# A change to a kernel

A Trainium2 kernel in raw Bass. Each change is traced through the code before it is run; then its result is given, and at the end why.

## The inputs

From the reference program:

~~~python
kernel_name = 'mk_flamingo_gated_d2_seqx_r4_45bed9'
~~~

The reference program's inputs, by name, type and shape:

~~~text
x: float32 [2, 512, 256]
ctx_1024: float32 [2, 1024, 256]
g_xattn: float32 [2]
g_ffn: float32 [2]
L0_xattn_cos: float32 [1024, 32]
L0_xattn_sin: float32 [1024, 32]
L0_xattn_ln_lat_g: float32 [256]
L0_xattn_ln_lat_b: float32 [256]
L0_xattn_ln_ctx_g: float32 [256]
L0_xattn_ln_ctx_b: float32 [256]
L0_xattn_Wq: float32 [256, 1024]
L0_xattn_Wkv: float32 [256, 2048]
L0_xattn_Wo: float32 [1024, 256]
L0_xattn_bo: float32 [256]
L0_ffn_wq: float32 [256, 256]
L0_ffn_wk: float32 [256, 256]
L0_ffn_wv: float32 [256, 256]
L0_ffn_wo: float32 [256, 256]
L0_ffn_w_router: float32 [256, 8]
L0_ffn_wg: float32 [8, 256, 704]
L0_ffn_wu: float32 [8, 256, 704]
L0_ffn_wd: float32 [8, 704, 256]
L0_ffn_g1: float32 [256]
L0_ffn_g2: float32 [256]
L1_xattn_Wq: float32 [256, 256]
L1_xattn_bq: float32 [256]
L1_xattn_Wk: float32 [256, 256]
L1_xattn_bk: float32 [256]
L1_xattn_Wv: float32 [256, 256]
L1_xattn_bv: float32 [256]
L1_ffn_wg: float32 [256, 8]
L1_ffn_W: float32 [8, 256, 256]
L1_ffn_b: float32 [8, 256]
~~~

## The kernel

This version passes the check below. Parts that the changes do not touch are left out, as marked.

~~~python
import concourse.bass as bass
from concourse import mybir
from contextlib import ExitStack
FP32 = mybir.dt.float32
F32R = mybir.dt.float32r
BF16 = mybir.dt.bfloat16
U32 = mybir.dt.uint32
ALU = mybir.AluOpType
ACT = mybir.ActivationFunctionType
AX = mybir.AxisListType
P = 128
BATCH, SEQ, CTX, DIM = 2, 512, 1024, 256
TOK = BATCH * SEQ
CTOK = BATCH * CTX
NT, NCT = TOK // P, CTOK // P
KC = DIM // P
HALF = 512
LAT_HEADS, LAT_D = 16, 64
PAIRS = LAT_HEADS // 2
CLIP = 11.0
GROUPS, GH, HD = 4, 4, 16
HPAD = 32
# ... lines 23 to 38 left out
        self.ident = self.const[:, C_IDENT:C_IDENT + P]
        self.ident_bf, self.causq_bf = self.const_bf[:, 0, :], self.const_bf[:, 1, :]
        self.causk_bf, self.ones_bf = self.const_bf[:, 2, :], self.const_bf[:, 3, :]
    def sem(self, name):
        self.sems.append(self.nc.alloc_semaphore(name=name))
        return self.sems[-1]
# ... lines 45 to 48 left out
def wait(eng, sem, value):
    if not isinstance(value, int) or value > 0:
        eng.wait_ge(sem, value)
# ... lines 52 to 87 left out
def norm_stage(nc, core, tag, src, n, norms, gain, bias, hi, lo, keep=None, dram=None):
    with ExitStack() as ctx:
        def sb(name, shape, dt=FP32):
            return ctx.enter_context(nc.sbuf_tensor(f"{tag}_{name}", shape, dt))
# ... lines 92 to 97 left out
        banks = [ctx.enter_context(nc.psum_tensor(f"{tag}_bank{i}", [P, HALF], FP32)) for i in range(2)]
        loaded, stats_done, aggr_done = core.sem(f"{tag}_loaded"), core.sem(f"{tag}_stats"), core.sem(f"{tag}_aggr")
        sq_done, var_ready, std_ready = core.sem(f"{tag}_sq"), core.sem(f"{tag}_var"), core.sem(f"{tag}_std")
        rstd_done, normed, turned = core.sem(f"{tag}_rstd"), core.sem(f"{tag}_normed"), core.sem(f"{tag}_turned")
        evacuated, hi_done, lo_done = core.sem(f"{tag}_evac"), core.sem(f"{tag}_hi"), core.sem(f"{tag}_lo")
        blocks = [(q, c) for q in range(n // 4) for c in range(KC)]
        K = len(norms)
        with nc.Block() as block:
# ... lines 106 to 157 left out
            def _(act):
# ... lines 159 to 161 left out
                for j, (q, c) in enumerate(blocks):
# ... lines 163 to 165 left out
                    scale = gain[:, c:c + 1] if gain is not None else 1.0
                    off = bias[:, c:c + 1] if bias is not None else 0.0
                    nc.scalar.activation(whole[:, j % 2, :], banks[j % 2][:, :], ACT.Identity, bias=off,
                                         scale=scale).then_inc(evacuated, 1)
def latent_stage(nc, core, lat, cn, w_dram, rope_dram, attn):
# ... lines 171 to 174 left out
    with ExitStack() as ctx:
        def sb(name, shape, dt=FP32):
            return ctx.enter_context(nc.sbuf_tensor(f"lat_{name}", shape, dt))
        def ps(name, shape):
            return ctx.enter_context(nc.psum_tensor(f"lat_{name}", shape, FP32))
# ... lines 180 to 190 left out
        inv = sb("inv", [P, 2, P])
        scores = [ps(f"scores{i}", [P, 2, HALF]) for i in range(2)]
        outs, proj, turn = ps("outs", [P, HALF]), ps("proj", [P, HALF]), ps("turn", [P, HALF])
# ... lines 194 to 201 left out
        def pairs(eng, first, pair, end, looped=PAIRS - 2):
# ... lines 203 to 210 left out
        with nc.Block() as block:
# ... lines 212 to 220 left out
            def _(pool):
                def split(p, k):
                    pool.wait_ge(s["w_hi"], p + 1)
                    nc.gpsimd.tensor_tensor(w[k][1][:, :, :], w_raw[:, :, :], w[k][0][:, :, :].bitcast(FP32),
                                            ALU.subtract).then_inc(s["w_lo"], 1)
                def add_up(p, n):
# ... lines 227 to 234 left out
                    first = probs[:, (n - 1) % 4, :, :] if c == 1 else acc[:, :, :]
                    nc.gpsimd.tensor_tensor(acc[:, :, :], first, probs[:, n % 4, :, :], ALU.add).then_inc(s["summed"], 1)
                def first():
# ... lines 238 to 246 left out
            def _(pe):
                def score(p, k, n):
                    if n == 0:
                        wait(pe, s["kt_made"], p * 4 + 4)
                        wait(pe, s["qt_made"], p * 2 + 2)
                    wait(pe, s["exped"], p * STEPS + (n - 1))
                    b, c = divmod(n, STEPS // 2)
                    for h in range(2):
                        rows, ks = slice(64 * h, 64 * h + 64), slice(b * CTX + c * P, b * CTX + (c + 1) * P)
                        qs = slice(b * SEQ, (b + 1) * SEQ)
                        last = products(nc, scores[n % 2][:, h, :], [x[rows, ks] for x in kt[k]],
                                        [x[rows, qs] for x in qt[k]], True, True)
                    last.then_inc(s["scored"], 1)
# ... lines 260 to 301 left out
                def spread_sums(p, b):
                    if b:
                        wait(pe, s["bc_done"], p * 2 + 1)
                    elif not isinstance(p, int) or p < PAIRS - 1:
                        wait(pe, s["kt_made"], p * 4 + 8)
                    else:
                        wait(pe, s["bc_done"], p * 2)
                    wait(pe, s["summed"], p * (2 * SUMS) + (b + 1) * SUMS)
                    for h in range(2):
                        last = nc.tensor.matmul(turn[64 * h:64 * h + 64, :], ones, acc[:, h, :], start=True, stop=True, skip_group_check=True)
                    last.then_inc(s["bc_full"], 1)
                def first():
# ... lines 314 to 320 left out
                def pair(p, k):
                    ahead = not (isinstance(p, int) and p == PAIRS - 1)
# ... lines 323 to 342 left out
            def _(act):
                def weights_hi(p, k):
                    wait(act, s["w_loaded"], p * 16 + 16)
                    wait(act, s["q_full"], p * 2 - 2)
                    nc.scalar.copy(w[k][0][:, :, :], w_raw[:, :, :]).then_inc(s["w_hi"], 1)
                def exp(p, n):
# ... lines 349 to 351 left out
                    nc.scalar.activation(probs[:, n % 4, :, :], scores[n % 2][:, :, :], ACT.Exp,
                                         scale=LAT_D ** -0.5).then_inc(s["exped"], 1)
# ... lines 354 to 359 left out
                def raw_out(p, b):
                    wait(act, s["pv_done"], p * STEPS + 8 * (b + 1))
                    nc.scalar.copy(attn[:, bass.ts(p, 1), b * SEQ:(b + 1) * SEQ], outs[:, :].unsqueeze(1)).then_inc(s["raw_done"], 1)
                def first():
# ... lines 364 to 367 left out
                def pair(p, k):
                    ahead = not (isinstance(p, int) and p == PAIRS - 1)
# ... lines 370 to 383 left out
            def _(dve):
# ... lines 385 to 388 left out
                def rotate(p, j):
# ... lines 390 to 403 left out
                    nc.vector.tensor_tensor(keys[:, j, :, :], rot_a[:, :, :], rot_b[:, :, :], ALU.add).then_inc(s["keys_made"], 1)
                def split_keys(p, k, i):
                    cols = slice(i * HALF, (i + 1) * HALF)
                    wait(dve, s["turned"], p * 4 + (i + 1))
# ... lines 408 to 418 left out
                def normalise(p, b, q):
                    cols = slice(q * P, (q + 1) * P)
                    wait(dve, s["bc_full"], p * 2 + (b + 1))
                    if q == 0:
                        wait(dve, s["raw_done"], p * 2 + (b + 1))
                    nc.vector.reciprocal(inv[:, q % 2, :], turn[:, cols]).then_inc(s["inv_q"], 1)
                    wait(dve, s["inv_q"], p * 8 + (4 * b + q + 1))
                    part = attn[:, bass.ts(p, 1), b * SEQ + q * P:b * SEQ + (q + 1) * P]
# ... lines 427 to 429 left out
                def first():
                    dve.wait_ge(s["rope_made"], 32)
                    nc.vector.tensor_scalar(rope[:, :, 1, :], rope[:, :, 2, :], -1.0, None, ALU.mult).then_inc(s["negsin"], 1)
# ... lines 433 to 439 left out
                def pair(p, k):
                    ahead = not (isinstance(p, int) and p == PAIRS - 1)
# ... lines 442 to 457 left out
def add_projected(nc, core, tag, attn, w_dram, n_chunks, base, out, bias_dram=None, gate=None):
    with ExitStack() as ctx:
# ... lines 460 to 462 left out
        banks = [ctx.enter_context(nc.psum_tensor(f"{tag}_bank{i}", [P, DIM], FP32)) for i in range(2)]
        w_loaded, full, biased, added = (core.sem(f"{tag}_{n}") for n in ("w_loaded", "full", "biased", "added"))
        with nc.Block() as block:
# ... lines 466 to 471 left out
            def _(pe):
                pe.wait_ge(w_loaded, 32 if bias_dram is not None else 16)
                for t in range(NT):
                    if t >= 2:
                        pe.wait_ge(biased if bias_dram is not None else added, t - 1)
# ... lines 477 to 481 left out
            def _(dve):
                if bias_dram is not None:
                    dve.wait_ge(w_loaded, 32)
                for t in range(NT):
                    dve.wait_ge(full, t + 1)
                    if bias_dram is None:
                        nc.vector.tensor_tensor(out[:, t, :], banks[t % 2][:, :], base[:, t, :], ALU.add).then_inc(added, 1)
                    else:
                        nc.vector.tensor_tensor(tmp[:, t, :], banks[t % 2][:, :], bias[:, :], ALU.add).then_inc(biased, 1)
                        dve.wait_ge(biased, t + 1)
                        nc.vector.scalar_tensor_tensor(out[:, t, :], tmp[:, t, :], gate, base[:, t, :],
                                                       ALU.mult, ALU.add).then_inc(added, 1)
                dve.wait_ge(added, NT)
def values_stage(nc, core, tag, src, w, n, out, bias=None):
    with ExitStack() as ctx:
        banks = [ctx.enter_context(nc.psum_tensor(f"{tag}_bank{i}", [P, 2, DIM], FP32)) for i in range(2)]
        bias_sb = ctx.enter_context(nc.sbuf_tensor(f"{tag}_bias", [P, DIM], FP32))
        full, copied, bias_loaded = core.sem(f"{tag}_full"), core.sem(f"{tag}_copied"), core.sem(f"{tag}_bias")
        with nc.Block() as block:
# ... lines 501 to 505 left out
            def _(pe):
                for j in range(n // 2):
                    wait(pe, copied, j - 1)
                    for i in range(2):
                        rows = slice((2 * j + i) * P, (2 * j + i + 1) * P)
                        for c in range(KC):
                            last = products(nc, banks[j % 2][:, i, :], [x[:, c, rows] for x in src],
# ... lines 513 to 515 left out
            def _(dve):
                if bias is not None:
                    dve.wait_ge(bias_loaded, 16)
                for j in range(n // 2):
                    dve.wait_ge(full, j + 1)
                    dst = out[:, 2 * j:2 * j + 2, :]
                    if bias is not None:
                        op = nc.vector.tensor_tensor(dst, banks[j % 2][:, :, :], bias_sb[:, :].unsqueeze(1).to_broadcast([P, 2, DIM]), ALU.add)
                    else:
                        op = nc.vector.tensor_copy(dst, banks[j % 2][:, :, :])
                    op.then_inc(copied, 1)
                dve.wait_ge(copied, n // 2)
def small_attention(nc, core, tag, qsrc, ksrc, v_all, w_dram, causal, attn, rope_dram=None, cols_dram=None):
    C = ksrc[0].shape[2] // P // BATCH
    KB = C * P // HALF
    S = 2 * C
    M = (NT // BATCH) * GH
    rotary = rope_dram is not None
    NB = KB + 1
    if rotary:
        PIECES = [(0, 0), (0, P), (1, 2 * P), (1, 3 * P)]
        NW = 4 * P
    else:
        PIECES = [(0, 0)] + [(j + 1, P) for j in range(KB)]
# ... lines 540 to 548 stand in the diff
            return ctx.enter_context(nc.sbuf_tensor(f"{tag}_{name}", shape, dt))
        def ps(name, shape):
            return ctx.enter_context(nc.psum_tensor(f"{tag}_{name}", shape, FP32))
        w_raw = sb("w_raw", [P, KC, NW])
        w = [sb(f"w{x}", [P, KC, NW], F32R) for x in ("hi", "lo")]
        cols = sb("cols", [P, GROUPS, 2])
        group_cols = sb("group_cols", [P, 1, 2])
        rope = sb("rope", [P, 2, HALF])
        rot = sb("rot", [P, 2, HALF])
        whole = sb("whole", [P, BATCH, NB, HALF])
        kt = [[sb(f"kt{k}{x}", [P, C * P], F32R) for x in ("hi", "lo")] for k in range(2)]
        q_hi, q_lo, q_low = sb("q_hi", [P, HALF], F32R), sb("q_lo", [P, HALF]), sb("q_low", [P, HALF])
        qm = [[sb(f"qm{k}{x}", [P, GH, HALF], F32R) for x in ("hi", "lo")] for k in range(2)]
# ... lines 562 to 575 stand in the diff
        class Unit:
            def __init__(self, g, b):
                self.g, self.b = g, b
                self.first, self.last = isinstance(g, int) and (g, b) == (0, 0), isinstance(g, int) and (g, b) == (GROUPS - 1, 1)
            def count(self, per, more=0):
                return self.g * (2 * per) + (self.b * per + more)
            def next(self):
                return Unit(self.g, 1) if self.b == 0 else Unit(self.g + 1, 0)
            def after_next(self):
                return Unit(self.g + 1, self.b)
            def projects(self):
                return not (isinstance(self.g, int) and self.g == GROUPS - 1)
            def before(self):
                return Unit(self.g, 0) if self.b == 1 else Unit(self.g - 1, 1)
        def units(eng, first, unit, end):
            first(Unit(0, 0))
            for b in range(BATCH):
                unit(Unit(0, b))
            with eng.Fori(1, GROUPS - 1) as g:
                for b in range(BATCH):
                    unit(Unit(g, b))
            for b in range(BATCH):
                unit(Unit(GROUPS - 1, b))
            end(Unit(GROUPS - 1, 1))
        with nc.Block() as block:
            @block.sync
            def _(sp):
                sp.dma_start(w_raw[:, :, :], w_dram[0]).then_inc(s["w_loaded"], 16)
                sp.dma_start(cols[:, :, :], cols_dram).then_inc(s["tables"], 16)
                if rotary:
                    sp.dma_start(rope[:, :, :], rope_dram).then_inc(s["tables"], 16)
                for g in range(1, GROUPS):
                    sp.wait_ge(s["w_lo"], g)
                    sp.dma_start(w_raw[:, :, :], w_dram[g]).then_inc(s["w_loaded"], 16)
            @block.gpsimd
            def _(pool):
                def split_weights(g):
                    wait(pool, s["w_hi"], g + 1)
                    nc.gpsimd.tensor_tensor(w[1][:, :, :], w_raw[:, :, :], w[0][:, :, :].bitcast(FP32), ALU.subtract).then_inc(s["w_lo"], 1)
                def add_rotated(u):
                    for j in range(NB):
                        wait(pool, s["proj_out"], u.count(NPJ, 2 * j + 2))
                        wait(pool, s["lo_done"], u.count(NB, j + 1 - 2 * NB))
                        nc.gpsimd.tensor_tensor(whole[:, u.b, j, :], rot[:, 0, :], rot[:, 1, :], ALU.add).then_inc(s["whole_done"], 1)
                def low_parts(u):
                    for j in range(NB):
                        wait(pool, s["hi_done"], u.count(NB, j + 1))
                        hi = q_hi[:, :] if j == 0 else kt[u.b][0][:, (j - 1) * HALF:j * HALF]
                        lo = q_lo[:, :] if j == 0 else kt[u.b][1][:, (j - 1) * HALF:j * HALF]
                        if j == 0:
# ... lines 626 to 632 stand in the diff
                    nc.gpsimd.memset(buf[:, :, :, HD:HPAD], 0.0).then_inc(s["preset"], 1)
                pool.wait_ge(s["preset"], 3)
                for buf in vals:
                    nc.gpsimd.memset(buf[:, :, :, HD:HD + 1], 1.0).then_inc(s["preset"], 1)
# ... lines 637 to 665 stand in the diff
                    for c in range(KC):
                        last = products(nc, work[:, :], [x[:, c, col:col + P] for x in w],
                                        [x[:, c, n0:n0 + HALF] for x in src], c == 0, c == KC - 1)
                    last.then_inc(s["proj_full"], 1)
                def score_max(u, x):
                    m, j = divmod(x, KB)
                    tq, h = divmod(m, GH)
# ... lines 673 to 679 stand in the diff
                                            kt[u.b][0][:, j * HALF:j * HALF + keys], start=True, stop=not causal, skip_group_check=True)
                    if causal:
# ... lines 682 to 690 stand in the diff
                def score(u, n, between=lambda: None):
                    c, hp = divmod(n, 2)
                    if n == 0:
                        wait(pe, s["qm_lo"], u.count(1, 1))
                        wait(pe, s["lo_done"], u.count(NB, NB))
                    wait(pe, s["exped"], u.count(S, n - 1))
                    w0 = width(c)
                    for i in range(2):
                        if i:
                            between()
                        last = products(nc, slots[n % 2][:, i, w0:HALF], [x[:, c * P:(c + 1) * P] for x in kt[u.b]],
                                        [x[:, 2 * hp + i, w0:HALF] for x in qm[u.b]], True, not causal)
                        if causal:
                            last = nc.tensor.matmul(slots[n % 2][:, i, w0:w0 + P], core.ident_bf, core.causk_bf,
                                                    start=False, stop=True, skip_group_check=True)
                    last.then_inc(s["scored"], 1)
                def values(u, c):
                    w0 = width(c)
                    if c == 0:
                        wait(pe, s["v_staged"], u.count(1, 1))
                        wait(pe, s["raw_done"], u.count(1))
                    wait(pe, s["exped"], u.count(S, 2 * c + 2))
                    for h in range(GH):
                        last = nc.tensor.matmul(outs[HPAD * h:HPAD * (h + 1), w0:HALF], vals[u.b][:, c, h, :],
                                                probs[:, (2 * c + h // 2) % 4, h % 2, w0:HALF], start=c == 0, stop=c == C - 1,
                                                skip_group_check=True)
# ... lines 717 to 723 stand in the diff
                    for v in (u, u.next()):
                        for i in range(NPJ):
# ... lines 726 to 732 stand in the diff
                    for n in range(S):
                        maxima = [x for x in range(X) if nxt and max_at[x] == n]
# ... lines 735 to 758 stand in the diff
                    wait(act, s["w_loaded"], g * 16 + 16)
                    wait(act, s["proj_full"], g * (2 * NPJ))
                    nc.scalar.copy(w[0][:, :, :], w_raw[:, :, :]).then_inc(s["w_hi"], 1)
                    if not rotary:
                        nc.scalar.copy(group_cols[:, :, :], cols[:, bass.ts(g, 1), :]).then_inc(s["cols_ready"], 1)
                def piece(u, i):
                    j = PIECES[i][0]
                    wait(act, s["proj_full"], u.count(NPJ, i + 1))
                    wait(act, s["lo_done"], u.count(NB, j + 1 - 2 * NB))
                    if i == 0 and u.b == 0:
                        wait(act, s["cols_ready"], u.g + 1)
                    nc.scalar.activation(whole[:, u.b, j, :], work[:, :], ACT.Identity,
                                         bias=group_cols[:, 0, 0:1] if j else group_cols[:, 0, 1:2]).then_inc(s["proj_out"], 1)
                def high_parts(u):
                    for j in range(NB):
                        if rotary:
                            wait(act, s["whole_done"], u.count(NB, j + 1))
                        else:
                            wait(act, s["proj_out"], u.count(NPJ, j + 1))
                        if j == 0:
                            wait(act, s["qm_hi"], u.count(1))
                        dst = kt[u.b][0][:, (j - 1) * HALF:j * HALF] if j else q_hi[:, :]
                        nc.scalar.copy(dst, whole[:, u.b, j, :]).then_inc(s["hi_done"], 1)
                def stage_values(u):
                    wait(act, s["pv_done"], u.count(C, -C))
                    nc.scalar.copy(vals[u.b][:, :, :, 0:HD],
                                   v_all[:, u.b * C:(u.b + 1) * C, bass.ts(u.g, GH * HD)].rearrange("p t (h d) -> p t h d", d=HD)).then_inc(s["v_staged"], 1)
                def exp(u, n):
                    c = n // 2
                    w0 = width(c)
                    wait(act, s["scored"], u.count(S, n + 1))
                    wait(act, s["pv_done"], u.count(C, c - 1))
                    nc.scalar.activation(probs[:, n % 4, :, w0:HALF], slots[n % 2][:, :, w0:HALF], ACT.Exp,
# ... lines 792 to 828 stand in the diff
                def piece(u, i):
                    j = PIECES[i][0]
                    wait(dve, s["proj_full"], u.count(NPJ, i + 1))
                    if i % 2 == 0:
                        wait(dve, s["whole_done"], u.count(NB, j))
                    add = cols[:, bass.ts(u.g, 1), 0 if j else 1] if i % 2 == 0 else 0.0
                    nc.vector.scalar_tensor_tensor(rot[:, i % 2, :], work[:, :], add, rope[:, i % 2, :], ALU.add, ALU.mult).then_inc(s["proj_out"], 1)
                def mask_queries(u):
                    wait(dve, s["hi_done"], u.count(NB, 1))
                    wait(dve, s["scored"], u.count(S, -S))
                    for h in range(GH):
                        last = nc.vector.tensor_scalar(qm[u.b][0][:, h, :], q_hi[:, :].bitcast(FP32), mask[h], None, ALU.mult)
                    last.then_inc(s["qm_hi"], 1)
                def maximum(u, x):
                    m, j = divmod(x, KB)
                    keys = (m // GH + 1) * P if causal else HALF
                    wait(dve, s["max_scored"], u.count(X, x + 1))
                    nc.vector.tensor_reduce(mx[:, m, j:j + 1], mbank[:, x % 2, 0:keys], AX.X, ALU.max).then_inc(s["max_done"], 1)
                def negate(u):
                    wait(dve, s["max_done"], u.count(X, X))
                    nc.vector.tensor_reduce(mx_all[:, :], mx[:, :, :], AX.X, ALU.max).then_inc(s["max_all"], 1)
                    wait(dve, s["max_all"], u.count(1, 1))
# ... lines 851 to 893 stand in the diff
                                    piece(u.after_next(), i)
                        for x in maxima[before_piece:]:
# ... lines 896 to 924 stand in the diff
    def then(self, instruction):
        instruction.then_inc(self.sem, 1)
        self.n += 1
        self.eng.wait_ge(self.sem, self.n)
def router_probs(nc, core, dve, chain, logits_full, e_ready, exp_done, bank, buf, small):
    def wide(v):
        return v.unsqueeze(2).to_broadcast([P, NT, EXPERTS])
    dve.wait_ge(logits_full, 1)
    logits = bank[:, 0:NT * EXPERTS].rearrange("p (t e) -> p t e", e=EXPERTS)
    chain.then(nc.vector.tensor_reduce(small[:, 0, :], logits, AX.X, ALU.max))
    nc.vector.tensor_tensor(buf, logits, wide(small[:, 0, :]), ALU.subtract).then_inc(e_ready, 1)
    dve.wait_ge(exp_done, 1)
    chain.then(nc.vector.tensor_reduce(small[:, 1, :], buf, AX.X, ALU.add))
    chain.then(nc.vector.reciprocal(small[:, 2, :], small[:, 1, :]))
    chain.then(nc.vector.tensor_tensor(buf, buf, wide(small[:, 2, :]), ALU.mult))
def route_stage(nc, core, tokens, w_dram, combine):
    with ExitStack() as ctx:
        def sb(name, shape, dt=FP32):
            return ctx.enter_context(nc.sbuf_tensor(f"route_{name}", shape, dt))
        w = [sb("w_raw", [P, KC, EXPERTS]), sb("w_hi", [P, KC, EXPERTS], F32R), sb("w_lo", [P, KC, EXPERTS], F32R)]
# ... lines 945 to 947 left out
        bank = ctx.enter_context(nc.psum_tensor("route_bank", [P, HALF], FP32))
        w_loaded, w_split, full, e_ready, exp_done, steps = (core.sem(f"route_{n}") for n in
# ... lines 950 to 989 left out
def experts_stage(nc, core, tokens, combine, h, gu_dram, down_dram):
    GU = 2 * HIDDEN
    with ExitStack() as ctx:
        def sb(name, shape, dt=FP32):
            return ctx.enter_context(nc.sbuf_tensor(f"moe_{name}", shape, dt))
# ... lines 995 to 1004 left out
        s = {n: core.sem(f"moe_{n}") for n in names}
# ... lines 1006 to 1008 left out
        with nc.Block() as block:
            @block.sync
            def _(sp):
                def load(e):
                    wait(sp, s["lo"], e * 2)
                    sp.dma_start(gu_raw[:, :, :], gu_dram[bass.ts(e, 1)].rearrange("a p k n -> p (a k) n")).then_inc(s["loaded"], 16)
                    sp.dma_start(down_raw[:, :, :], down_dram[bass.ts(e, 1)].rearrange("a p k n -> p (a k) n")).then_inc(s["loaded"], 16)
                repeat(sp, EXPERTS, load)
            @block.gpsimd
            def _(pool):
                def split(e, k, prev):
                    wait(pool, s["loaded"], e * 32 + 32)
                    if prev:
                        wait(pool, s["y_full"], e * NT - NT)
                    nc.gpsimd.tensor_copy(gu[k][0][:, :, :], gu_raw[:, :, :]).then_inc(s["hi"], 1)
                    nc.gpsimd.tensor_copy(down[k][0][:, :, :], down_raw[:, :, :]).then_inc(s["hi"], 1)
                    wait(pool, s["hi"], e * 2 + 2)
                    nc.gpsimd.tensor_tensor(gu[k][1][:, :, :], gu_raw[:, :, :], gu[k][0][:, :, :].bitcast(FP32),
                                            ALU.subtract).then_inc(s["lo"], 1)
                    nc.gpsimd.tensor_tensor(down[k][1][:, :, :], down_raw[:, :, :], down[k][0][:, :, :].bitcast(FP32),
                                            ALU.subtract).then_inc(s["lo"], 1)
# ... lines 1030 to 1032 left out
            def _(pe):
                def two_experts(i):
                    for k in range(2):
                        e = i * 2 + k
                        wait(pe, s["lo"], e * 2 + 2)
                        for n in range(BATCH):
                            toks = slice(n * HALF, (n + 1) * HALF)
                            for c in range(HCHUNKS):
# ... lines 1041 to 1051 left out
                                last.then_inc(s["units"], 1)
# ... lines 1053 to 1107 left out
def gated_add(nc, core, tag, h, gate):
    added = core.sem(f"{tag}_added")
# ... lines 1110 to 1115 left out
def switch_stage(nc, core, tokens, wr_dram, w_dram, bias_dram, gate, out):
    with ExitStack() as ctx:
        def sb(name, shape, dt=FP32):
            return ctx.enter_context(nc.sbuf_tensor(f"switch_{name}", shape, dt))
# ... lines 1120 to 1130 left out
        turn = ctx.enter_context(nc.psum_tensor("switch_turn", [EXPERTS, 2, HALF], FP32))
        acc = [ctx.enter_context(nc.psum_tensor(f"switch_acc{i}", [P, HALF], FP32)) for i in range(4)]
# ... lines 1133 to 1232 left out
def split_stage(nc, core, tag, jobs):
    with ExitStack() as ctx:
        raw = [ctx.enter_context(nc.sbuf_tensor(f"{tag}_raw{i}", list(hi.shape), FP32)) for i, (_d, hi, _l) in enumerate(jobs)]
        loaded = [core.sem(f"{tag}_loaded{i}") for i in range(len(jobs))]
        hi_done, lo_done = core.sem(f"{tag}_hi"), core.sem(f"{tag}_lo")
# ... lines 1238 to 1253 left out
def program(nc, a, out, until=99):
    with ExitStack() as ctx:
        core = Core(nc, ctx)
        par, gates = core.par, core.gates
        load_stage(nc, core, a["x"], a["const"], a["par"], a["gates"])
        def pair(stack, name, cols):
            return [stack.enter_context(nc.sbuf_tensor(f"{name}_{x}", [P, KC, cols], F32R)) for x in ("hi", "lo")]
        with ExitStack() as st:
            attn = st.enter_context(nc.sbuf_tensor("lat_attn", [P, PAIRS, TOK], FP32))
# ... lines 1263 to 1271 left out
        with ExitStack() as st:
            h = st.enter_context(nc.sbuf_tensor("ffn_h", [P, NT, DIM], FP32))
            attn = st.enter_context(nc.sbuf_tensor("self_attn", [P, GROUPS, TOK], FP32))
# ... lines 1275 to 1297 left out
        with ExitStack() as st:
            attn = st.enter_context(nc.sbuf_tensor("ctx_attn", [P, GROUPS, TOK], FP32))
# ... lines 1300 to 1315 left out
def store(nc, core, out, rows=None):
# ... lines 1317 to 1407 left out
~~~

## The check

Each version is built for the chip and then run in the instruction-level simulator with its race detector on. The run must end, and the outputs must be finite and agree with the reference within bounds. A version can fail by a data race, a semaphore race, a deadlock, NaN or inf, wrong values, a read of memory that it has not written, or a refusal by the build. The simulator fills memory that was never written with NaN and refuses most reads of bytes that still belong to an earlier tile.

## Change 1, to the kernel above

~~~diff
--- before.py
+++ after.py
@@ -540,9 +540,11 @@
         NW = 2 * P
     NPJ = len(PIECES)
     X = M * KB
-    piece_at = [2 + i * (S - 4) // NPJ for i in range(NPJ)]
-    turn_at = S - 2
-    max_at = [2 + x * (turn_at - 2) // X for x in range(X)]
+    first_max = 1 if causal else 0
+    turn_at = S - 3
+    piece_at = [2, 4, 6, 7] if causal else [3, 6, 9]
+    max_at = [first_max + x * (turn_at - first_max) // X for x in range(X)]
+    BEFORE_TURN = sum(at <= turn_at for at in piece_at)
     SCALE = HD ** -0.5
     with ExitStack() as ctx:
         def sb(name, shape, dt=FP32):
@@ -562,14 +564,14 @@
         vals = [sb(f"v{k}", [P, C, GH, HPAD]) for k in range(2)]
         mx, mx_all, neg = sb("mx", [P, M, KB]), sb("mx_all", [P, M]), sb("neg", [P, NT // BATCH, GH, HPAD])
         probs = sb("probs", [P, 4, 2, HALF])
-        raw, inv = sb("raw", [P, HALF]), sb("inv", [P, HALF])
+        raw, inv, sums = sb("raw", [P, HALF]), sb("inv", [P, HALF]), sb("sums", [P, HALF])
         slots = [ps(f"scores{i}", [P, 2, HALF]) for i in range(2)]
         outs, work = ps("outs", [P, HALF]), ps("work", [P, HALF])
         mbank = ps("maxima", [P, 2, HALF])
         sel_den = core.const[:, C_SELDEN:C_SELDEN + P]
         mask = [core.const[:, C_MASK + h:C_MASK + h + 1] for h in range(GH)]
         names = ("preset tables cols_ready w_loaded w_hi w_lo v_staged proj_full proj_out whole_done hi_done lo_done qm_hi max_scored max_done max_all "
-                 "neg_done neg_turned low_done qm_lo scored exped pv_done raw_done spread_full inv_done normed").split()
+                 "neg_done neg_turned low_done qm_lo scored exped pv_done raw_done spread_full sums_out inv_done normed").split()
         s = {n: core.sem(f"{tag}_{n}") for n in names}
         def width(c):
             return c * P if causal else 0
@@ -626,7 +628,7 @@
                             wait(pool, s["low_done"], u.count(1))
                         nc.gpsimd.tensor_tensor(lo, whole[:, u.b, j, :], hi.bitcast(FP32), ALU.subtract).then_inc(s["lo_done"], 1)
                 def normalise(u):
-                    wait(pool, s["inv_done"], u.count(1, 1))
+                    wait(pool, s["inv_done"], u.count(4, 4))
                     nc.gpsimd.tensor_tensor(attn[:, bass.ts(u.g, 1), u.b * SEQ:(u.b + 1) * SEQ], raw[:, :].unsqueeze(1),
                                             inv[:, :].unsqueeze(1), ALU.mult).then_inc(s["normed"], 1)
                 for buf in (vals[0], vals[1], neg):
@@ -637,29 +639,27 @@
                 nc.gpsimd.memset(neg[:, :, :, 0:HD], 0.0).then_inc(s["preset"], 1)
                 def first(u):
                     split_weights(0)
-                    if rotary:
-                        add_rotated(u)
-                    low_parts(u)
-                    if rotary:
-                        add_rotated(u.next())
+                    for v in (u, u.next()):
+                        if rotary:
+                            add_rotated(v)
+                        low_parts(v)
                 def unit(u):
                     if u.b == 0 and u.projects():
                         split_weights(u.g + 1)
-                    if not u.last:
-                        low_parts(u.next())
-                    if not u.first:
+                    if causal and not u.first:
                         normalise(u.before())
-                    if rotary and u.projects():
-                        add_rotated(u.after_next())
-                units(pool, first, unit, normalise)
+                    if u.projects():
+                        if rotary:
+                            add_rotated(u.after_next())
+                        low_parts(u.after_next())
+                units(pool, first, unit, normalise if causal else lambda u: None)
             @block.tensor
             def _(pe):
-                def project(u, i):
+                def project(u, i, after_turn=False):
                     j, col = PIECES[i]
-                    if i == 0:
-                        if u.b == 0:
-                            wait(pe, s["w_lo"], u.g + 1)
-                        wait(pe, s["low_done"], u.count(1, -1))
+                    if i == 0 and u.b == 0:
+                        wait(pe, s["w_lo"], u.g + 1)
+                    wait(pe, s["low_done"], u.count(1, 0 if after_turn else -1))
                     wait(pe, s["proj_out"], u.count(NPJ, i))
                     src = ksrc if j else qsrc
                     n0 = u.b * C * P + (j - 1) * HALF if j else u.b * SEQ
@@ -673,7 +673,8 @@
                     if x == 0:
                         wait(pe, s["qm_hi"], u.count(1, 1))
                         wait(pe, s["hi_done"], u.count(NB, NB))
-                        wait(pe, s["inv_done"], u.count(1, -1))
+                        if causal:
+                            wait(pe, s["sums_out"], u.count(1, -1))
                     wait(pe, s["max_done"], u.count(X, x - 1))
                     keys = (tq + 1) * P if causal else HALF
                     last = nc.tensor.matmul(mbank[:, x % 2, 0:keys], qm[u.b][0][:, h, tq * P:(tq + 1) * P],
@@ -682,9 +683,9 @@
                         last = nc.tensor.matmul(mbank[:, x % 2, tq * P:(tq + 1) * P], core.ident_bf, core.causq_bf,
                                                 start=False, stop=True, skip_group_check=True)
                     last.then_inc(s["max_scored"], 1)
-                def turn_neg(u):
+                def turn_neg(u, ahead):
                     wait(pe, s["neg_done"], u.count(1, 1))
-                    wait(pe, s["proj_out"], u.count(NPJ, NPJ if u.last else 2 * NPJ))
+                    wait(pe, s["proj_out"], u.count(NPJ, NPJ + ahead))
                     for t in range(NT // BATCH):
                         last = nc.tensor.transpose(work[:, t * P:(t + 1) * P], neg[:, t, :, :].rearrange("p h d -> p (h d)"), core.ident)
                     last.then_inc(s["neg_turned"], 1)
@@ -717,7 +718,7 @@
                     last.then_inc(s["pv_done"], 1)
                 def spread_sums(u):
                     wait(pe, s["raw_done"], u.count(1, 1))
-                    wait(pe, s["max_done"], u.count(X, X if u.last else 2 * X))
+                    wait(pe, s["max_done"], u.count(X, X))
                     nc.tensor.matmul(mbank[:, 0, :], sel_den, raw[:, :], start=True, stop=True).then_inc(s["spread_full"], 1)
                 def first(u):
                     pe.wait_ge(s["preset"], 6)
@@ -726,7 +727,7 @@
                             project(v, i)
                     for x in range(X):
                         score_max(u, x)
-                    turn_neg(u)
+                    turn_neg(u, NPJ)
                     score(u, 0)
                 def unit(u):
                     nxt = None if u.last else u.next()
@@ -735,24 +736,24 @@
                         def some(parts):
                             for _ in range(-(-len(maxima) // parts)):
                                 score_max(nxt, maxima.pop(0))
+                        if causal and n == 1 and not u.first:
+                            spread_sums(u.before())
                         if n + 1 < S:
                             score(u, n + 1, lambda: some(4))
+                        elif nxt:
+                            score(nxt, 0)
                         some(3)
                         if u.projects():
                             for i in range(NPJ):
                                 if piece_at[i] == n:
-                                    project(u.after_next(), i)
-                        if n == 1 and not u.first:
-                            spread_sums(u.before())
+                                    project(u.after_next(), i, piece_at[i] > turn_at)
                         if n == turn_at and nxt:
-                            turn_neg(nxt)
+                            turn_neg(nxt, BEFORE_TURN if u.projects() else 0)
                         some(2)
                         if n % 2:
                             values(u, n // 2)
                         some(1)
-                        if n == S - 1 and nxt:
-                            score(nxt, 0)
-                units(pe, first, unit, spread_sums)
+                units(pe, first, unit, spread_sums if causal else lambda u: None)
             @block.scalar
             def _(act):
                 def weights_hi(g):
@@ -792,37 +793,45 @@
                                          scale=SCALE).then_inc(s["exped"], 1)
                 def raw_out(u):
                     wait(act, s["pv_done"], u.count(C, C))
-                    wait(act, s["normed"], u.count(1))
-                    nc.scalar.copy(raw[:, :], outs[:, :]).then_inc(s["raw_done"], 1)
+                    if causal:
+                        wait(act, s["normed"], u.count(1))
+                        nc.scalar.copy(raw[:, :], outs[:, :]).then_inc(s["raw_done"], 1)
+                    else:
+                        nc.scalar.copy(attn[:, bass.ts(u.g, 1), u.b * SEQ:(u.b + 1) * SEQ], outs[:, :].unsqueeze(1)).then_inc(s["raw_done"], 1)
+                def mask_low(u):
+                    wait(act, s["low_done"], u.count(1, 1))
+                    for h in range(GH):
+                        last = nc.scalar.activation(qm[u.b][1][:, h, :], q_low[:, :], ACT.Identity, scale=mask[h])
+                    last.then_inc(s["qm_lo"], 1)
                 def first(u):
                     act.wait_ge(s["preset"], 6)
                     act.wait_ge(s["tables"], 32 if rotary else 16)
                     weights_hi(0)
-                    if not rotary:
-                        for i in range(NPJ):
-                            piece(u, i)
-                    high_parts(u)
-                    if not rotary:
-                        for i in range(NPJ):
-                            piece(u.next(), i)
+                    for v in (u, u.next()):
+                        if not rotary:
+                            for i in range(NPJ):
+                                piece(v, i)
+                        high_parts(v)
                     stage_values(u)
+                    mask_low(u)
                 def unit(u):
                     nxt = None if u.last else u.next()
                     for n in range(S):
+                        if n == 0 and not u.first:
+                            raw_out(u.before())
                         exp(u, n)
-                        if n == 0:
-                            if nxt:
-                                high_parts(nxt)
-                            if not u.first:
-                                raw_out(u.before())
-                            if u.b == 0 and u.projects():
-                                weights_hi(u.g + 1)
+                        if n == 0 and u.b == 0 and u.projects():
+                            weights_hi(u.g + 1)
                         if not rotary and u.projects():
                             for i in range(NPJ):
                                 if piece_at[i] == n:
                                     piece(u.after_next(), i)
-                        if nxt and n == 5:
+                        if nxt and n == turn_at - 1:
                             stage_values(nxt)
+                        if nxt and n == turn_at:
+                            mask_low(nxt)
+                        if n == S - 1 and u.projects():
+                            high_parts(u.after_next())
                 units(act, first, unit, raw_out)
             @block.vector
             def _(dve):
@@ -851,43 +860,47 @@
                     wait(dve, s["neg_turned"], u.count(1))
                     nc.vector.tensor_scalar(neg[:, :, :, HD:HD + 1].bitcast(F32R), mx_all[:, :].rearrange("p (t h a) -> p t h a", h=GH, a=1),
                                             -1.0, None, ALU.mult).then_inc(s["neg_done"], 1)
-                def mask_low(u):
+                def add_low(u):
                     wait(dve, s["neg_turned"], u.count(1, 1))
                     wait(dve, s["lo_done"], u.count(NB, 1))
+                    wait(dve, s["qm_lo"], u.count(1))
                     nc.vector.tensor_tensor(q_low[:, :], work[:, :], q_lo[:, :], ALU.add).then_inc(s["low_done"], 1)
-                    wait(dve, s["low_done"], u.count(1, 1))
-                    for h in range(GH):
-                        last = nc.vector.tensor_scalar(qm[u.b][1][:, h, :], q_low[:, :], mask[h], None, ALU.mult)
-                    last.then_inc(s["qm_lo"], 1)
-                def invert(u):
+                def sums_out(u):
                     wait(dve, s["spread_full"], u.count(1, 1))
-                    wait(dve, s["normed"], u.count(1))
-                    nc.vector.reciprocal(inv[:, :], mbank[:, 0, :]).then_inc(s["inv_done"], 1)
+                    nc.vector.tensor_copy(sums[:, :], mbank[:, 0, :]).then_inc(s["sums_out"], 1)
+                def invert(u, q):
+                    part = slice(q * P, (q + 1) * P)
+                    wait(dve, s["sums_out"], u.count(1, 1))
+                    if q == 0:
+                        wait(dve, s["normed"], u.count(1))
+                    nc.vector.reciprocal(inv[:, part], sums[:, part]).then_inc(s["inv_done"], 1)
+                def last_sums(u):
+                    sums_out(u)
+                    for q in range(4):
+                        invert(u, q)
                 def first(u):
                     dve.wait_ge(s["preset"], 6)
                     dve.wait_ge(s["tables"], 32 if rotary else 16)
-                    if rotary:
-                        for i in range(NPJ):
-                            piece(u, i)
-                    mask_queries(u)
-                    if rotary:
-                        for i in range(NPJ):
-                            piece(u.next(), i)
+                    for v in (u, u.next()):
+                        if rotary:
+                            for i in range(NPJ):
+                                piece(v, i)
+                        mask_queries(v)
                     for x in range(X):
                         maximum(u, x)
                     negate(u)
-                    mask_low(u)
+                    add_low(u)
                 def unit(u):
                     nxt = None if u.last else u.next()
                     for n in range(S):
-                        if nxt and n == 0:
-                            mask_queries(nxt)
-                        if n == 1 and not u.first:
-                            invert(u.before())
+                        if causal and not u.first and n == 1:
+                            sums_out(u.before())
                         maxima = [x for x in range(X) if nxt and max_at[x] == n]
                         before_piece = -(-len(maxima) // 2)
                         for x in maxima[:before_piece]:
                             maximum(nxt, x)
+                        if causal and not u.first and 2 <= n < 6:
+                            invert(u.before(), n - 2)
                         if rotary and u.projects():
                             for i in range(NPJ):
                                 if piece_at[i] == n:
@@ -896,29 +909,38 @@
                             maximum(nxt, x)
                         if nxt and n == turn_at:
                             negate(nxt)
-                            mask_low(nxt)
-                units(dve, first, unit, invert)
+                            add_low(nxt)
+                        if n == S - 1 and u.projects():
+                            mask_queries(u.after_next())
+                units(dve, first, unit, last_sums if causal else lambda u: None)
 def add_heads(nc, core, attn, gate):
     with ExitStack() as ctx:
-        banks = [ctx.enter_context(nc.psum_tensor(f"heads_bank{i}", [P, P], FP32)) for i in range(2)]
-        turned, added = core.sem("heads_turned"), core.sem("heads_added")
+        banks = [ctx.enter_context(nc.psum_tensor(f"heads_bank{i}", [P, GROUPS * GH, HPAD], FP32)) for i in range(2)]
+        inv = ctx.enter_context(nc.sbuf_tensor("heads_inv", [P, NT, GROUPS * GH, 1], FP32))
+        normed = ctx.enter_context(nc.sbuf_tensor("heads_normed", [P, NT, GROUPS * GH, HD], FP32))
+        turned, inverted, divided, added = (core.sem(f"heads_{n}") for n in ("turned", "inverted", "divided", "added"))
         with nc.Block() as block:
             @block.tensor
             def _(pe):
-                for u in range(NT * GROUPS):
-                    t, g = divmod(u, GROUPS)
-                    if u >= 2:
-                        pe.wait_ge(added, u - 1)
-                    nc.tensor.transpose(banks[u % 2][:, :], attn[:, g, t * P:(t + 1) * P], core.ident).then_inc(turned, 1)
+                for t in range(NT):
+                    if t >= 2:
+                        pe.wait_ge(divided, t - 1)
+                    for g in range(GROUPS):
+                        last = nc.tensor.transpose(banks[t % 2][:, g * GH:(g + 1) * GH, :].rearrange("p h d -> p (h d)"),
+                                                   attn[:, g, t * P:(t + 1) * P], core.ident)
+                    last.then_inc(turned, 1)
             @block.vector
             def _(dve):
-                for u in range(NT * GROUPS):
-                    t, g = divmod(u, GROUPS)
-                    dve.wait_ge(turned, u + 1)
-                    part = core.x[:, t, g * 64:(g + 1) * 64].rearrange("p (h d) -> p h d", d=HD)
-                    nc.vector.scalar_tensor_tensor(part, banks[u % 2][:, :].rearrange("p (h d) -> p h d", d=HPAD)[:, :, 0:HD],
-                                                   gate, part, ALU.mult, ALU.add).then_inc(added, 1)
-                dve.wait_ge(added, NT * GROUPS)
+                for t in range(NT):
+                    dve.wait_ge(turned, t + 1)
+                    nc.vector.reciprocal(inv[:, t, :, :], banks[t % 2][:, :, HD:HD + 1]).then_inc(inverted, 1)
+                    dve.wait_ge(inverted, t + 1)
+                    nc.vector.tensor_tensor(normed[:, t, :, :], banks[t % 2][:, :, 0:HD],
+                                            inv[:, t, :, :].to_broadcast([P, GROUPS * GH, HD]), ALU.mult).then_inc(divided, 1)
+                    dve.wait_ge(divided, t + 1)
+                    nc.vector.scalar_tensor_tensor(core.x[:, t, :], normed[:, t, :, :].rearrange("p h d -> p (h d)"), gate,
+                                                   core.x[:, t, :], ALU.mult, ALU.add).then_inc(added, 1)
+                dve.wait_ge(added, NT)
 class Chain:
     def __init__(self, eng, sem):
         self.eng, self.sem, self.n = eng, sem, 0
~~~

### Trace

1. The diff in order.
 - Schedule: `first_max`, `turn_at = S - 3`, `piece_at`, `max_at`, `BEFORE_TURN`.
 - New SBUF `sums` (2 KiB per partition) and semaphore `sums_out`. `inv_done` now counts 4 per unit.
 - Pool: `first` runs `low_parts` for two units; `unit` runs it for `after_next`; `normalise` is causal only.
 - PE: `project` gets `after_turn`; `score_max`, `turn_neg` and `spread_sums` change waits; `score(nxt, 0)` moves before `values`.
 - ACT: `raw_out` may write `attn`; new `mask_low`; `high_parts` moves to `n == S - 1` and, in `first`, runs for units 0 and 1 in a row.
 - DVE: `add_low`, `sums_out`, four quarter `invert`s, `mask_queries` two units ahead.
 - `add_heads`: PSUM banks [P,16,32], SBUF `inv` and `normed`, semaphores `inverted` and `divided`.

2. Sizes. Self case with 512 keys: C=4, KB=1, S=8, X=16, and NB=2, NPJ=4 when rotary. turn_at=5, `max_at` runs 1..4, `BEFORE_TURN`=2. Context case with 1024 keys: C=8, KB=2, S=16, X=32, NB=3, NPJ=3. turn_at=13, `max_at` runs 0..12, `BEFORE_TURN`=3. `count(per, more)` is k*per+more for unit index k.

3. Does `spread_sums` overwrite `mbank[:, 0, :]` while maxima are still read? In unit k it handles unit k-1 and waits `max_done` kX, although unit k's maxima reach (k+1)X. PE has already passed `turn_neg` of unit k, which waits `neg_done` k+1, and `negate` waits `max_done` (k+1)X. The order is transitive. `score_max` x=0 of unit k+1 then waits `sums_out` k, so the copy precedes its write.

4. Is `sums` reused safely? `sums_out` for unit k-1 waits `spread_full` k, after `raw_done` k, after `normed` k-1, after `inv_done` 4(k-1). Those are all the inverts of unit k-2. `normalise` waits 4k for unit k-1, exactly four quarters. `invert` waits `sums_out` for its same-engine read, as the Trainium skill's Vector page requires.

5. `work` bank. In unit k, `turn_neg(nxt)` waits `proj_out` (k+1)NPJ + NPJ + BEFORE_TURN. Causal at k=0 this is 4+4+2=10: units 0 and 1 plus two pieces of unit 2. Pieces at n=6 and 7 wait `low_done` k+2, after `add_low` read `work`. In the final group `ahead` is 0. The counts close.

6. Can the causal middle trip deadlock? At unit k, n=2, PE issues maxima 4 and 5, piece 0, then 6 and 7; DVE takes 4 and 5, invert 0, piece 0, then 6 and 7. Pool waits for invert 3 at n=5, then runs `add_rotated(k+2)`, which the DVE piece at n=6 needs. Piece 3 at n=7 gives the last `whole_done`, and ACT `high_parts` follows. `score(nxt,0)` needs exp n=6 and `qm_lo` k+2, made at n=5. No cycle appears.

7. Steady reuse of `kt` and `qm`. `high_parts(k+2)` follows exp(k,S-1), hence `scored` (k+1)S. `mask_queries(k+2)` waits the same number. `mask_low(k+1)` follows exps of unit k, so unit k-1's scores are complete. `q_low` is rewritten only after `qm_lo`. These close.

8. `q_hi` has one buffer. Readers are DVE `mask_queries` and Pool `low_parts` (j=0: `whole - q_hi`). The writer's guard is `if j == 0: wait(act, s["qm_hi"], u.count(1))`, which covers the DVE reader only. What orders the Pool reader? In a steady unit k, `high_parts(k+2)` comes after `mask_low(k+1)`, which waits `low_done` k+2; `add_low(k+1)` waits `lo_done` (k+1)NB+1. The Pool subtraction of unit k+1 is therefore complete.

9. The same question for `first`, rotary. `high_parts(unit 1)` waits `whole_done` 3, incremented by Pool `add_rotated(unit 1)`, queued after `low_parts(unit 0)`. Both are elementwise on the same partitions, so each core does them in turn. Closed.

10. The same question for `first`, non-rotary, NB=3. ACT runs piece(0) three times, `high_parts(0)` (hi_done 1..3), piece(1) three times, then `high_parts(1)` j=0, which writes `q_hi`. Its waits are `proj_out` 4, its own count, and `qm_hi` 1. Pool `low_parts(0)` j=0 waits `hi_done` 1 and reads `q_hi`, incrementing `lo_done` to 1. Does any ACT wait reach `lo_done` 1?
 - piece(1) waits `lo_done` 3+j+1-6, at most 0 for j=0..2, so nothing is emitted.
 - piece(1) waits `proj_full` 4..6. PE `project(1,i)` waits `low_done` 1-1=0, `proj_out`, and for unit 0 `w_lo` 1; `w_lo` comes before `low_parts` on Pool.
 - `qm_hi` 1 comes from DVE after `hi_done` 1 and `scored` -S, with no wait on `lo_done`.
 - `cols_ready` is ACT's own.
None reaches the Pool subtraction. The old code ran `high_parts(nxt)` after `exp(u, 0)`: `scored` 1 followed PE's wait for `lo_done` NB. The move removed that link, and `mask_low(u)`, which would restore it, stands after both calls.

11. Does timing help? Several ACT operations and projections separate the write from the time the Pool read becomes ready, so the values may be right, but no semaphore says so. The Trainium skill's overview describes engines as independent processors whose unsynchronised access to one memory is a hazard. The stage-call lines are omitted, but the `if not rotary` paths and the separate `ctx_attn` stage show the form is in use.

12. `add_heads`: 16*32*4 = 2048 bytes, one bank per tile. Transposes for t wait `divided` t-1, after both DVE reads of tile t-2. `inverted` and `divided` order the chain. Column HD holds the sum, from the 1.0 column of `vals`; HD+1..31 are not used. Each DVE instruction has one PSUM input at most. The non-causal `attn` now carries raw sums, which this division normalises.

13. Weighing: space, counts, arithmetic and progress look sound. The one open access is ACT's `q_hi` write for unit 1 against Pool's `q_hi` read for unit 0 in the non-rotary prologue. Missing ordering is present on every schedule, so a race detector should be expected to report it; only a detector that needs actual overlap could let it by.

Verdict before the run: it fails with a data race (chance of passing: 23 in 100).

### Result

The version failed with a data race.

~~~text
RaceCondition: Single-core race (core 0)
WRITE(cross_q_hi) without proper synchronization with prior op READ(cross_q_hi) which is Pool instruction #218, but this WRITE is only synchronized with Pool instructions through #217.
Prior Instruction I-9255 :  PL TensorTensor wait:S[cross_hi_done]>=1 out=[dt.float32@cross_q_lo_set:[[512, 128], [1, 512]]] in=[dt.float32@cross_whole_set:[[3072, 128], [1, 512]], dt.float32@cross_q_hi_set:[[512, 128], [1, 512]]] op=AluOpType.subtract  update:S[cross_lo_done]++1
Current Instruction I-11103 : ACT TensorCopy wait:S[cross_qm_hi]>=1 out=[dt.float32r@cross_q_hi_set:[[512, 128], [1, 512]]] in=[dt.float32@cross_whole_set+1536:[[3072, 128], [1, 512]]]  update:S[cross_hi_done]++1
~~~

## Trying a fix

Step 10 found this: I-9255 is unit 0's Pool subtraction #218, which raises `cross_lo_done` to 1, and I-11103 is unit 1's ACT copy, ordered only through #217. That copy needs a wait for the preceding unit's first `lo_done`, placed beside its `qm_hi` guard.

~~~diff
--- before.py
+++ after.py
@@ -779,4 +779,5 @@
                         if j == 0:
                             wait(act, s["qm_hi"], u.count(1))
+                            wait(act, s["lo_done"], u.count(NB, 1 - NB))
                         dst = kt[u.b][0][:, (j - 1) * HALF:j * HALF] if j else q_hi[:, :]
                         nc.scalar.copy(dst, whole[:, u.b, j, :]).then_inc(s["hi_done"], 1)
~~~

Unit 1 now waits `lo_done` 1, the increment of the racing read; unit 0 gets 1 - NB and emits nothing. Later units wait for a count that `add_low` already required before `mask_low`, so no cycle appears: Pool's first subtraction needs only `hi_done` 1. Only Pool raises `lo_done`, in order. No space is added. The remaining risk is a second fault later in the context stage or in `add_heads`. Chance of passing: 86 in 100.

The patched version passed the check.

The run confirms that the wait closes the race and that nothing else fails the check; the patched version was not run on a chip. It cures the fault and gives up the overlap of unit 1's `q_hi` copy, and of the ACT work queued behind it, with unit 0's subtraction. For later units the order already held. "needs only `hi_done` 1" is too narrow: Pool must first pass its `preset` wait and `split_weights(0)`, which waits `w_hi` 1, and in the rotary form `add_rotated` of unit 0. In the non-rotary form this still closes no cycle: Pool raises `preset` itself, and ACT raises `w_hi` 1 before either `high_parts`.

## Why change 1 failed

The rule is that a rewrite must be ordered after every read of the value it replaces. It comes from the message, and the Trainium skill's overview calls unsynchronised access a real hazard. In the passing kernel `high_parts(nxt)` came after `exp(u, 0)`, which waited `scored` 1, and PE's `score` had waited `lo_done` 3. A chip has no ordering here either and could subtract unit 1's values, though the gap may hide it (not run).

The trace in hindsight. The prediction of a data race was right. Step 10 decided it: it tested the ACT waits before the unit 1 write against `lo_done` 1, found none that reached it, and named the pair in the message. Its numbers recount correctly: `proj_out` 4, `qm_hi` 1, `proj_full` 4 to 6.

Step 11 inferred from the printed paths, with the stage calls left out, that the non-rotary form runs. The message bears this out: the `cross_whole` row of 3072 elements is `BATCH * NB * HALF` with NB=3, while the rotary `PIECES` fill only two parts. Its doubt about timing is settled for the checker, which reported missing synchronisation. The message did not name step 8's steady case or step 9's rotary prologue. The patched line also waits there, for counts that those steps show to be ordered already.

To carry over. When a change moves a rewrite of a buffer, as here where a prologue prepares two units back to back through one buffer, list every read of the old value. Check that each is ordered before the rewrite, by a wait, a chain of waits or the order of one engine where that suffices. Evaluate each threshold for the first units too, where a wait may ask for nothing.
